# A change to a kernel

A Trainium2 kernel in raw Bass. Each change is traced through the code before it is run; then its result is given, and at the end why.

## The inputs

From the reference program:

~~~python
kernel_name = 'mk_xattn_ffn_d1_seqx_r8_822f3d'
~~~

The reference program's inputs, by name, type and shape:

~~~text
x: float32 [16, 128, 256]
ctx_2048: float32 [16, 128, 256]
L0_xattn_ssm_kernel: float32 [16, 256]
L0_xattn_D: float32 [16]
L0_ffn_w_gate: float32 [256, 8]
L0_ffn_W1: float32 [8, 256, 128]
L0_ffn_b1: float32 [8, 128]
L0_ffn_W2: float32 [8, 128, 256]
L0_ffn_b2: float32 [8, 256]
~~~

## The kernel

This version passes the check below. Parts that the changes do not touch are left out, as marked.

~~~python
from contextlib import ExitStack
import concourse.bass as bass
from concourse import mybir
B, HD, L = 16, 128, 256
H, DH = 16, 8
E, I = 8, 128
P = 128
GB = 4
G = B // GB
NC = L // P
CB = NC * GB
TOK = GB * P
ND = DH // 2 + 1
NPAIR = ND * DH
W = DH + ND - 1
HS = 2
STEPS = H // HS
HALF = H // 2
RING = 4
ZW = 72
EPS = 1e-5
EULER = 2.718281828459045
def block_kernel(nc, x, k_src, toep_src, d_src, wgate, w1, b1t, w2, b2, out):
    F32 = mybir.dt.float32
    F32R = mybir.dt.float32r
    ALU = mybir.AluOpType
    ACT = mybir.ActivationFunctionType
    AX = mybir.AxisListType.X
    ctx = ExitStack()
    with ctx:
        def sb(name, shape, dt=F32):
            return ctx.enter_context(nc.sbuf_tensor(name, shape, dt))
        def pb(name):
            return ctx.enter_context(nc.psum_tensor(name, [P, 512], F32))
        def sem(name):
            return ctx.enter_context(nc.semaphore(name))
# ... lines 37 to 110 left out
        x_in = sem("x_in")
# ... lines 112 to 121 left out
        low_ok = sem("low_ok")
# ... lines 123 to 137 left out
        x2_ok = sem("x2_ok")
# ... lines 139 to 157 left out
        hw_ok = sem("hw_ok")
        hh_ok = sem("hh_ok")
        hl_ok = sem("hl_ok")
        m2_ok = sem("m2_ok")
        out_ok = sem("out_ok")
        MOMENTS = 5
        PARTS = 4
        ROUTE_MAX, ROUTE_SECOND, ROUTE_PAIR = 2, 8, 16
        ROUTE = 25
        def after(eng, s, value):
            if not isinstance(value, int) or value > 0:
                eng.wait_ge(s, value)
        def batches(g, first, n):
            return bass.ds(g * GB + first, n)
# ... lines 172 to 174 left out
        def _(sp):
            def load_k(g, i):
                hs = slice(i * HALF, (i + 1) * HALF)
                src = k_src[bass.ds(g, 1), :, hs].rearrange("g p h n -> p (g h) n")
                sp.dma_start(kx[:, hs].rearrange("p h c b w -> p h (c b w)"), src).then_inc(kx_in[i], 16)
            def next_k(g):
                for i in range(2):
                    sp.wait_ge(kv_ok, g * STEPS + (i + 1) * (STEPS // 2))
                    load_k(g + 1, i)
            def store(n):
                for t in range(GB):
                    sp.wait_ge(out_ok, n * GB + t + 1)
                    sp.dma_start(out[batches(n, t, 1)].rearrange("b p l -> p b l"),
                                 x_sb[:, batches(n, t, 1), :]).then_inc(stored, 16)
            load_k(0, 0)
            sp.dma_start(x_sb[:, 0:GB, :], x[0:GB].rearrange("b p l -> p b l")).then_inc(x0_in, 16)
            sp.dma_start(d_sb[:], d_src).then_inc(d_in, 16)
            for i, s in enumerate(toep_in):
                h0 = i * toep_rows
                sp.dma_start(toep[:, h0:h0 + toep_rows, :], toep_src[:, h0:h0 + toep_rows, :]).then_inc(s, 16)
                if i == 0:
                    load_k(0, 1)
            sp.dma_start(x_sb[:, GB:B, :], x[GB:B].rearrange("b p l -> p b l")).then_inc(x_in, 16)
            for c in range(NC):
                sp.dma_start(w1_raw[:, c], w1[:, c * P:(c + 1) * P].rearrange("e p i -> p e i")).then_inc(w_in, 16)
            sp.dma_start(w2_raw[:], w2.rearrange("e i l -> i e l")).then_inc(w_in, 16)
            sp.dma_start(wg_sb[:], wgate.rearrange("(c p) e -> p c e", p=P)).then_inc(w_in, 16)
            sp.dma_start(b1_sb[:], b1t).then_inc(w_in, 16)
            sp.dma_start(b2_sb[0:E, :], b2).then_inc(w_in, 16)
            sp.dma_start(b2_sb[E:2 * E, :], b2).then_inc(w_in, 16)
            next_k(0)
            with nc.sync.Fori(1, G - 1) as g:
                next_k(g)
                store(g - 1)
            store(G - 2)
            store(G - 1)
            sp.wait_ge(stored, 16 * B)
        WEIGHTS = 7 * 16
        @block.tensor
        def _(pe):
            def product(o, parts, start, stop):
                (ah, al), (bh, bl) = parts
                nc.tensor.matmul(o, ah, bh, start=start, stop=False)
                nc.tensor.matmul(o, ah, bl, start=False, stop=False)
                return nc.tensor.matmul(o, al, bh, start=False, stop=stop)
            def inputs_T(n):
                after(pe, lT_ok, n - 1)
                after(pe, cT_ok, n - 1)
                pe.wait_ge(xn_ok, (n + 1) * GB)
                for c in range(NC):
                    for b in range(GB):
                        t = nc.tensor.transpose(tr_ps[c][:, b * P:(b + 1) * P],
                                                xn[:, b, c * P:(c + 1) * P], ident[:])
                    t.then_inc(xnT_ps, 1)
            def convolve(g, s, first=False):
                pe.wait_ge(kv_ok, g * STEPS + s + 1)
                for hh in range(HS):
                    h = s * HS + hh
                    if first and h % toep_rows == 0:
                        pe.wait_ge(toep_ok, h // toep_rows + 1)
                    after(pe, z_ok, g * H + h - 1)
                    yp, k = y_ps[h % 2], kv[:, s % RING, hh, :]
                    n = GB * NPAIR
                    nc.tensor.matmul(yp[:, 0:2 * n], toep[:, h, 0:P], k, start=True, stop=False)
                    nc.tensor.matmul(yp[:, n:2 * n], toep[:, h, P:2 * P], k[:, 0:n],
                                     start=False, stop=True).then_inc(y_ok, 1)
            def up(n, e):
                if e >= 2:
                    pe.wait_ge(gelu_ok, n * E + e - 1)
                for c in range(NC):
                    t = product(m1_ps[e % 2][:], ((w1h[:, c, e, :], w1l[:, c, e, :]), (xh[:, c, :], xl[:, c, :])),
                                c == 0, c == NC - 1)
                t.then_inc(m1_ok, 1)
            def combine_T(n):
                pe.wait_ge(route, (n + 1) * ROUTE)
                for t in range(GB):
                    last = nc.tensor.transpose(tr_ps[1][0:2 * E, t * P:(t + 1) * P], comb2[:, t, :], ident[:])
                last.then_inc(cT_ps, 1)
            def spread(n, e):
                if e == 0:
                    pe.wait_ge(cT_ok, n + 1)
                elif e >= 2:
                    pe.wait_ge(hw_ok, n * E + e - 1)
                nc.tensor.matmul(ob_ps[e % 2][:], pickr[:, e, :], cT[:], start=True, stop=True).then_inc(cb_ok, 1)
            def down(n, t):
                if t == 0:
                    pe.wait_ge(hh_ok, (n + 1) * E)
                    pe.wait_ge(hl_ok, (n + 1) * E)
                elif t >= 2:
                    pe.wait_ge(out_ok, n * GB + t - 1)
                o = ob_ps[t % 2][:, 0:L]
                tok = slice(t * P, (t + 1) * P)
                for e in range(E):
                    product(o, ((hh[:, e, tok], hl[:, e, tok]), (w2h[:, e, :], w2l[:, e, :])), e == 0, False)
                nc.tensor.matmul(o, cT[:, tok], b2h[:], start=False, stop=False)
                nc.tensor.matmul(o, cT[:, tok], b2l[:], start=False, stop=True).then_inc(m2_ok, 1)
            def attention_T(g, nxt):
                pe.wait_ge(o_ok, (g + 1) * STEPS)
                for p in range(2):
                    if p == 0 and nxt:
                        pe.wait_ge(qx_ok[1], (g + 2) * NC)
                    for bb in range(2):
                        for c in range(NC):
                            t = nc.tensor.transpose(tr_ps[p][:, bb * L + c * P:bb * L + (c + 1) * P],
                                                    o_sb[:, c * GB + 2 * p + bb, :], ident[:])
                    t.then_inc(oT_ps, 1)
            def normed_T(g):
                pe.wait_ge(xn2_ok, (g + 1) * GB)
                for c in range(NC):
                    for b in range(GB):
                        t = nc.tensor.transpose(tr_ps[c][:, b * P:(b + 1) * P],
                                                xn2[:, b, c * P:(c + 1) * P], ident[:])
                    t.then_inc(x2T_ps, 1)
            def logits_T(g):
                pe.wait_ge(xl_ok, (g + 1) * NC)
                for c in range(NC):
                    m = product(tr_ps[0][0:E, :], ((wgh[:, c, :], wgl[:, c, :]), (xh[:, c, :], xl[:, c, :])),
                                c == 0, c == NC - 1)
                m.then_inc(lT_ps, 1)
            def logits(g):
                pe.wait_ge(lT_ok, g + 1)
                for t in range(GB):
                    m = nc.tensor.matmul(tr_ps[1][:, t * E:(t + 1) * E], lT[:, t * P:(t + 1) * P], ident[0:E, 0:E],
                                         start=True, stop=True)
                m.then_inc(logit_ps, 1)
            def up_phase(t, att, exp, nxt):
                n = t - 1
                if att:
                    convolve(t, 4, exp is False)
                if exp:
                    up(n, 0)
                    up(n, 1)
                if att:
                    convolve(t, 5, exp is False)
                if exp:
                    up(n, 2)
                    combine_T(n)
                    spread(n, 0)
                if att:
                    convolve(t, 6, exp is False)
                if exp:
                    up(n, 3)
                    spread(n, 1)
                    up(n, 4)
                    spread(n, 2)
                if att:
                    convolve(t, 7, exp is False)
                if exp:
                    up(n, 5)
                    spread(n, 3)
                    spread(n, 4)
                if nxt:
                    inputs_T(t + 1)
                if exp:
                    up(n, 6)
                    spread(n, 5)
                    up(n, 7)
                    spread(n, 6)
                    spread(n, 7)
            def down_phase(t, tail, exp, nxt):
                n = t - 1
                if nxt:
                    convolve(t + 1, 0, not tail)
                if exp:
                    down(n, 0)
                if tail:
                    attention_T(t, nxt)
                if nxt:
                    convolve(t + 1, 1, not tail)
                if exp:
                    down(n, 1)
                    down(n, 2)
                if tail:
                    normed_T(t)
                if nxt:
                    convolve(t + 1, 2, not tail)
                if tail:
                    if not exp:
                        pe.wait_ge(high_ok, PARTS)
                        pe.wait_ge(low_ok, PARTS)
                        pe.wait_ge(pick_ok, 1)
                    logits_T(t)
                if exp:
                    down(n, 3)
                if tail:
                    logits(t)
                if nxt:
                    convolve(t + 1, 3, not tail)
            pe.wait_ge(consts, 1)
            inputs_T(0)
            down_phase(-1, False, False, True)
            up_phase(0, True, False, True)
            down_phase(0, True, False, True)
            with nc.tensor.Fori(1, G - 1) as t:
                up_phase(t, True, True, True)
                down_phase(t, True, True, True)
            up_phase(G - 1, True, True, False)
            down_phase(G - 1, True, True, False)
            up_phase(G, False, True, False)
            down_phase(G, False, True, False)
        @block.scalar
        def _(act):
            def inputs(n, i):
                after(act, z_ok, (n - 1) * H + (i + 1) * HALF)
                hs = slice(i * HALF, (i + 1) * HALF)
                for c in range(NC):
                    act.wait_ge(xnT_ps, n * NC + c + 1)
                    src = tr_ps[c][:].rearrange("p (b h i) -> p b h i", b=GB, h=H)[:, :, hs, :]
                    d = qx[:, hs, c, :, :].rearrange("p h b w -> p b h w")
                    nc.scalar.copy(d[:, :, :, 0:DH], src)
                    nc.scalar.copy(d[:, :, :, DH:W], src[:, :, :, 0:W - DH]).then_inc(qx_ok[i], 1)
            def norm(g, dst, rs, sh, shift, done):
                act.wait_ge(shift, g + 1)
                for b in range(GB):
                    nc.scalar.activation(dst[:, b, :], x_sb[:, batches(g, b, 1), :].rearrange("p b l -> p (b l)"),
                                         ACT.Identity, bias=sh[:, b:b + 1], scale=rs[:, b:b + 1]).then_inc(done, 1)
            def norm1(n):
                after(act, xnT_ps, n * NC)
                norm(n, xn, rs1, sh1, shift1, xn_ok)
            def normed(g):
                after(act, x2T_ps, g * NC)
                norm(g, xn2, rs2, sh2, shift2, xn2_ok)
                after(act, m1_ok, g * E)
                for c in range(NC):
                    act.wait_ge(x2T_ps, g * NC + c + 1)
                    nc.scalar.copy(xh[:, c, :], tr_ps[c][:]).then_inc(xh_ok, 1)
                act.wait_ge(lT_ps, g + 1)
                nc.scalar.copy(lT[:], tr_ps[0][0:E, :]).then_inc(lT_ok, 1)
            def gelu(n, e):
                act.wait_ge(m1_ok, n * E + e + 1)
                if e >= RING:
                    act.wait_ge(hw_ok, n * E + e - RING + 1)
                nc.scalar.activation(hg[:, e % RING, :], m1_ps[e % 2][:], ACT.Gelu,
                                     bias=b1_sb[:, e:e + 1], scale=1.0).then_inc(gelu_ok, 1)
            def high(n, e):
                act.wait_ge(hw_ok, n * E + e + 1)
                nc.scalar.copy(hh[:, e, :], hw[:, e % RING, :]).then_inc(hh_ok, 1)
            def router(n):
                act.wait_ge(route, n * ROUTE + 2)
                nc.scalar.activation(lexp[:], lsub[:], ACT.Exp).then_inc(lexp_ok, 1)
            def up_phase(t, exp, nxt):
                n = t - 1
                if exp:
                    router(n)
                    gelu(n, 0)
                    gelu(n, 1)
                    gelu(n, 2)
                    gelu(n, 3)
                    high(n, 0)
                if nxt:
                    norm1(t + 1)
                if exp:
                    gelu(n, 4)
                    high(n, 1)
                    high(n, 2)
                    gelu(n, 5)
                    high(n, 3)
                if nxt:
                    inputs(t + 1, 0)
                if exp:
                    high(n, 4)
                    gelu(n, 6)
                    high(n, 5)
                    gelu(n, 7)
                    high(n, 6)
                    high(n, 7)
                if nxt:
                    inputs(t + 1, 1)
            norm1(0)
            inputs(0, 0)
            inputs(0, 1)
            act.wait_ge(w_in, WEIGHTS)
            for dst, src in ((w1h, w1_raw), (w2h, w2_raw), (wgh, wg_sb[:]), (b2h, b2_sb[:])):
                nc.scalar.copy(dst[:], src).then_inc(high_ok, 1)
            up_phase(0, False, True)
            normed(0)
            act.wait_ge(low_ok, PARTS)
            with nc.scalar.Fori(1, G - 1) as t:
                up_phase(t, True, True)
                normed(t)
            up_phase(G - 1, True, False)
            normed(G - 1)
            up_phase(G, True, False)
        @block.vector
        def _(dve):
            def norm(g, st, mo, moments):
                k = [0]
                def step(ins):
                    k[0] += 1
                    ins.then_inc(moments, 1)
                    if k[0] < MOMENTS:
                        dve.wait_ge(moments, g * MOMENTS + k[0])
                for b in range(GB):
                    last = nc.vector.bn_stats(st[:, b, :], x_sb[:, batches(g, b, 1), :].rearrange("p b l -> p (b l)"))
                step(last)
                nc.vector.tensor_tensor(mo[:, 0], st[:, :, 1], st[:, :, 4], ALU.add)
                nc.vector.tensor_tensor(mo[:, 1], st[:, :, 1], st[:, :, 4], ALU.subtract)
                step(nc.vector.tensor_tensor(mo[:, 2], st[:, :, 2], st[:, :, 5], ALU.add))
                nc.vector.tensor_scalar(mo[:, 3], mo[:, 0], -0.5, None, ALU.mult)
                step(nc.vector.scalar_tensor_tensor(mo[:, 4], mo[:, 1], L / 4, mo[:, 1], ALU.mult, ALU.mult))
                step(nc.vector.tensor_tensor(mo[:, 5], mo[:, 4], mo[:, 2], ALU.add))
                step(nc.vector.tensor_scalar(mo[:, 6], mo[:, 5], 1 / L, EPS, ALU.mult, ALU.add))
                assert k[0] == MOMENTS
            def norm1(n):
                norm(n, st1, mo1, moments1)
            def norm2(g):
                norm(g, st2, mo2, moments2)
            def times_q(g, h):
                s, hh_ = h // HS, h % HS
                if h % HALF == 0:
                    dve.wait_ge(qx_ok[h // HALF], (g + 1) * NC)
                if hh_ == 0:
                    after(dve, o_ok, g * STEPS + s - RING + 1)
                dve.wait_ge(y_ok, g * H + h + 1)
                yv = y_ps[h % 2][:, 0:CB * NPAIR].rearrange("p (c d i) -> p c d i", c=CB, d=ND)
                q = qx[:, h, :, :, :].rearrange("p c b w -> p (c b) w")
# ... lines 491 to 499 left out
            def fold(g, s, k):
                if k == 0:
                    dve.wait_ge(z_ok, g * H + (s + 1) * HS)
                else:
                    dve.wait_ge(fold1, g * STEPS + s + 1)
                n = 32 >> k
                zz = z[:, s % RING].rearrange("p h c w -> p (h c) w")
                nc.vector.tensor_tensor(zz[:, :, 0:n], zz[:, :, 0:n], zz[:, :, n:2 * n],
                                        ALU.add).then_inc((fold1, fold2)[k], 1)
            def attend(g, s):
                for k in range(HS):
                    times_q(g, s * HS + k)
                    if s:
                        fold(g, s - 1, k)
            def attend_rest(g):
                for k in range(2):
                    fold(g, STEPS - 1, k)
            def residual(g):
                for p in range(2):
                    dve.wait_ge(oT_ps, g * 2 + p + 1)
                    xs = x_sb[:, batches(g, 2 * p, 2), :]
                    nc.vector.tensor_tensor(xs, xs, tr_ps[p][:].rearrange("p (b l) -> p b l", b=2),
                                            ALU.add).then_inc(x2_ok, 1)
            def stepper(n, done):
                k = [done]
                def step(ins, wait=True):
                    k[0] += 1
                    ins.then_inc(route, 1)
                    if wait:
                        dve.wait_ge(route, n * ROUTE + k[0])
                    return k[0]
                return step
            def wide(ap):
                return bass.AP(tensor=ap.tensor, offset=ap.offset, ap=[*ap.ap[:2], [0, E]])
            def router_max(n):
                step = stepper(n, 0)
                lg = tr_ps[1][:, 0:GB * E].rearrange("p (t e) -> p t e", t=GB)
                dve.wait_ge(logit_ps, n + 1)
                step(nc.vector.reduce_max(lmax[:], lg, AX))
                done = step(nc.vector.tensor_tensor(lsub[:], lg, wide(lmax[:]), ALU.subtract), wait=False)
                assert done == ROUTE_MAX
            def router_top(n):
                step = stepper(n, ROUTE_MAX)
                def first_of(found, oh):
                    step(nc.vector.tensor_tensor(eqr[:], found, rank_sb[:], ALU.mult))
                    step(nc.vector.reduce_max(first[:], eqr[:], AX))
                    step(nc.vector.tensor_tensor(oh, rank_sb[:], wide(first[:]), ALU.is_equal))
                dve.wait_ge(route, n * ROUTE + ROUTE_MAX)
                step(nc.vector.tensor_scalar(eq[:], lsub[:], 0.0, None, ALU.is_equal))
                first_of(eq[:], oh1[:])
                step(nc.vector.scalar_tensor_tensor(rest[:], oh1[:], -3e38, lsub[:], ALU.mult, ALU.add))
                done = step(nc.vector.reduce_max(second[:], rest[:], AX))
                assert done == ROUTE_SECOND
                step(nc.vector.tensor_tensor(eq[:], rest[:], wide(second[:]), ALU.is_equal))
                first_of(eq[:], oh2[:])
                dve.wait_ge(lexp_ok, n + 1)
                step(nc.vector.reduce_sum(lsum[:], lexp[:], AX))
                step(nc.vector.reciprocal(lrec[:], lsum[:]))
                dve.wait_ge(exp2_ok, n + 1)
                step(nc.vector.tensor_tensor(raw2[:], exp2[:], lrec[:], ALU.mult))
                done = step(nc.vector.tensor_tensor(tdif[:], raw2[:], lrec[:], ALU.subtract), wait=False)
                assert done == ROUTE_PAIR
            def router_combine(n):
                step = stepper(n, ROUTE_PAIR)
                dve.wait_ge(texp_ok, n + 1)
                step(nc.vector.tensor_scalar(tden[:], texp[:], 1.0, None, ALU.add))
                step(nc.vector.reciprocal(tw[:, :, 0], tden[:]))
                step(nc.vector.tensor_tensor(tw[:, :, 1], texp[:], tw[:, :, 0], ALU.mult))
                step(nc.vector.tensor_tensor(oh1w[:], oh1[:], wide(tw[:, :, 0]), ALU.mult), wait=False)
                step(nc.vector.tensor_tensor(oh2w[:], oh2[:], wide(tw[:, :, 1]), ALU.mult))
                step(nc.vector.tensor_tensor(comb[:], oh1w[:], oh2w[:], ALU.add))
                step(nc.vector.tensor_copy(combh[:], comb[:]))
                step(nc.vector.tensor_copy(comb2[:, :, 0:E], combh[:].bitcast(F32)), wait=False)
                done = step(nc.vector.tensor_tensor(comb2[:, :, E:2 * E], comb[:], combh[:].bitcast(F32),
                                                    ALU.subtract), wait=False)
                assert done == ROUTE
            def combine(n):
                dve.wait_ge(cT_ps, n + 1)
                nc.vector.tensor_copy(cT[:], tr_ps[1][0:2 * E, :]).then_inc(cT_ok, 1)
            def weigh(n, e):
                dve.wait_ge(gelu_ok, n * E + e + 1)
                dve.wait_ge(cb_ok, n * E + e + 1)
                if e >= RING:
                    dve.wait_ge(hh_ok, n * E + e - RING + 1)
                    dve.wait_ge(hl_ok, n * E + e - RING + 1)
                nc.vector.tensor_tensor(hw[:, e % RING, :], hg[:, e % RING, :], ob_ps[e % 2][:],
                                        ALU.mult).then_inc(hw_ok, 1)
            def lows(g):
                for c in range(NC):
                    dve.wait_ge(xh_ok, g * NC + c + 1)
                    nc.vector.tensor_tensor(xl[:, c, :], tr_ps[c][:], xh[:, c, :].bitcast(F32),
                                            ALU.subtract).then_inc(xl_ok, 1)
            def finish(n, t):
                dve.wait_ge(m2_ok, n * GB + t + 1)
                xs = x_sb[:, batches(n, t, 1), :].rearrange("p b l -> p (b l)")
                nc.vector.tensor_tensor(xs, xs, ob_ps[t % 2][:, 0:L], ALU.add).then_inc(out_ok, 1)
            def up_phase(t, att, exp, nxt):
                n = t - 1
                if exp:
                    router_top(n)
                if att:
                    attend(t, 4)
                if exp:
                    router_combine(n)
                if att:
                    attend(t, 5)
                if exp:
                    combine(n)
                    weigh(n, 0)
                if nxt:
                    norm1(t + 1)
                if att:
                    attend(t, 6)
                if exp:
                    weigh(n, 1)
                    weigh(n, 2)
                if att:
                    attend(t, 7)
                    attend_rest(t)
                if exp:
                    for e in range(3, E):
                        weigh(n, e)
            def down_phase(t, exp, nxt):
                n = t - 1
                if nxt:
                    attend(t + 1, 0)
                residual(t)
                dve.wait_ge(x2_ok, (t + 1) * 2)
                if exp:
                    finish(n, 0)
                norm2(t)
                if nxt:
                    attend(t + 1, 1)
                if exp:
                    finish(n, 1)
                    finish(n, 2)
                lows(t)
                if nxt:
                    attend(t + 1, 2)
                if exp:
                    finish(n, 3)
                router_max(t)
                if nxt:
                    attend(t + 1, 3)
            nc.vector.memset(z[:, :, :, :, NPAIR:ZW], 0.0)
            dve.wait_ge(x0_in, 16)
            norm1(0)
            dve.wait_ge(consts, 1)
            dve.wait_ge(d_in, 16)
            idb = bass.AP(tensor=ident, offset=0, ap=[[P, P], [0, H], [1, P]])
            diag = xn2[:].rearrange("p b l -> p (b l)")
            toep_heads = toep_rows
            for i, s in enumerate(toep_in):
                dwide = bass.AP(tensor=d_sb, offset=i * toep_rows, ap=[[H, P], [1, toep_rows], [0, P]])
                d1 = diag[:, (i % 2) * toep_rows * P:(i % 2 + 1) * toep_rows * P].rearrange("p (h l) -> p h l", l=P)
                idb = bass.AP(tensor=ident, offset=0, ap=[[P, P], [0, toep_rows], [1, P]])
                nc.vector.tensor_tensor(d1, idb, dwide, ALU.mult).then_inc(toep_mul, 1)
                dve.wait_ge(toep_mul, i + 1)
                dve.wait_ge(s, 16)
                hs = slice(i * toep_rows, (i + 1) * toep_rows)
                nc.vector.tensor_tensor(toep[:, hs, 0:P], toep[:, hs, 0:P], d1, ALU.add).then_inc(toep_ok, 1)
            for s in range(STEPS // 2):
                attend(0, s)
            dve.wait_ge(x_in, 16)
            up_phase(0, True, False, True)
            weights = [(w1l, w1_raw, w1h), (w2l, w2_raw, w2h), (wgl, wg_sb[:], wgh), (b2l, b2_sb[:], b2h)]
            for i, (low, full, high) in enumerate(weights):
                dve.wait_ge(high_ok, i + 1)
                nc.vector.tensor_tensor(low[:], full, high[:].bitcast(F32), ALU.subtract).then_inc(low_ok, 1)
            dve.wait_ge(consts, 2)
            nc.vector.tensor_copy(pickr[:], pick[:]).then_inc(pick_ok, 1)
            down_phase(0, False, True)
            with nc.vector.Fori(1, G - 1) as t:
                up_phase(t, True, True, True)
                down_phase(t, True, True)
            up_phase(G - 1, True, True, False)
            down_phase(G - 1, True, False)
            up_phase(G, False, True, False)
            for t in range(GB):
                finish(G - 1, t)
        @block.gpsimd
        def _(pool):
            def rstd(g, mo, rs, sh, moments, rstd_, shift):
                pool.wait_ge(moments, (g + 1) * MOMENTS)
                nc.gpsimd.tensor_tensor(rs[:], mo[:, 6], half[:], ALU.pow).then_inc(rstd_, 1)
                pool.wait_ge(rstd_, g + 1)
                nc.gpsimd.tensor_tensor(sh[:], mo[:, 3], rs[:], ALU.mult).then_inc(shift, 1)
            def rstd_1(n):
                rstd(n, mo1, rs1, sh1, moments1, rstd1, shift1)
            def rstd_2(g):
                rstd(g, mo2, rs2, sh2, moments2, rstd2, shift2)
            def pairs(g, s):
                if s % (STEPS // 2) == 0:
                    pool.wait_ge(kx_in[s * HS // HALF], (g + 1) * 16)
                after(pool, y_ok, g * H + (s - RING + 1) * HS)
                k = kx[:, s * HS:(s + 1) * HS].rearrange("p h c b w -> p (h c b) w")
                near = bass.AP(tensor=k.tensor, offset=k.offset, ap=[*k.ap[:2], [0, ND], [1, DH]])
                far = bass.AP(tensor=k.tensor, offset=k.offset, ap=[*k.ap[:2], [1, ND], [1, DH]])
                dst = kv[:, s % RING].rearrange("p h (c d i) -> p (h c) d i", d=ND, i=DH)
                nc.gpsimd.tensor_tensor(dst, near, far, ALU.mult).then_inc(kv_ok, 1)
            def folds(g, s):
                zz = z[:, s % RING].rearrange("p h c w -> p (h c) w")
                n = g * STEPS + s + 1
                pool.wait_ge(fold2, n)
                nc.gpsimd.tensor_tensor(zz[:, :, 0:8], zz[:, :, 0:8], zz[:, :, 8:16], ALU.add).then_inc(fold3, 1)
                pool.wait_ge(fold3, n)
                if s == 0:
                    after(pool, oT_ps, g * 2)
                dst = o_sb[:, :, s * HS * DH:(s + 1) * HS * DH].rearrange("p c (h j) -> p h c j", h=HS)
                zh = z[:, s % RING]
                nc.gpsimd.tensor_tensor(dst, zh[:, :, :, 0:8], zh[:, :, :, 64:72], ALU.add).then_inc(o_ok, 1)
            def low(n, e):
                pool.wait_ge(hh_ok, n * E + e + 1)
                nc.gpsimd.tensor_tensor(hl[:, e, :], hw[:, e % RING, :], hh[:, e, :].bitcast(F32),
                                        ALU.subtract).then_inc(hl_ok, 1)
            def second_exp(n):
                pool.wait_ge(route, n * ROUTE + ROUTE_SECOND)
                nc.gpsimd.tensor_tensor(exp2[:], euler[:], second[:], ALU.pow).then_inc(exp2_ok, 1)
            def pair_exp(n):
                pool.wait_ge(route, n * ROUTE + ROUTE_PAIR)
                nc.gpsimd.tensor_tensor(texp[:], euler[:], tdif[:], ALU.pow).then_inc(texp_ok, 1)
            def up_phase(t, att, exp, nxt):
                n = t - 1
                if exp:
                    second_exp(n)
                if att:
                    pairs(t, 6)
                if exp:
                    pair_exp(n)
                if att:
                    folds(t, 3)
                    pairs(t, 7)
                    folds(t, 4)
                if nxt:
                    rstd_1(t + 1)
                if exp:
                    low(n, 0)
                if att:
                    folds(t, 5)
                if nxt:
                    pairs(t + 1, 0)
                if exp:
                    low(n, 1)
                    low(n, 2)
                if att:
                    folds(t, 6)
                    folds(t, 7)
                if nxt:
                    pairs(t + 1, 1)
                if exp:
                    for e in range(3, E):
                        low(n, e)
            def down_phase(t, tail, nxt):
                if nxt:
                    pairs(t + 1, 2)
                if tail:
                    rstd_2(t)
                if nxt:
                    pairs(t + 1, 3)
                    folds(t + 1, 0)
                    pairs(t + 1, 4)
                    folds(t + 1, 1)
                    pairs(t + 1, 5)
                    folds(t + 1, 2)
            nc.gpsimd.memset(half[:], -0.5)
            nc.gpsimd.memset(euler[:], EULER)
            nc.gpsimd.memset(ones[:], 1.0).then_inc(fill_ok, 1)
            pool.wait_ge(fill_ok, 1)
            nc.gpsimd.affine_select(ident[:], ones[:], [[-1, P]], compare_op=ALU.is_equal, fill=0.0,
                                    base=0, channel_multiplier=1).then_inc(consts, 1)
            rstd_1(0)
            for s in range(2):
                pairs(0, s)
            nc.gpsimd.iota(rank_sb[:], [[0, GB], [-1, E]], base=E, channel_multiplier=0,
                           allow_small_or_imprecise_dtypes=True)
            nc.gpsimd.memset(pick[:], 0.0).then_inc(fill_ok, 1)
            for r in range(2):
                pool.wait_ge(fill_ok, 2 + r)
                nc.gpsimd.affine_select(pick[:], pick[:], [[-1, E], [0, P]], compare_op=ALU.not_equal, fill=1.0,
                                        base=-r * E, channel_multiplier=1).then_inc((fill_ok, consts)[r], 1)
            down_phase(-1, False, True)
            up_phase(0, True, False, True)
            down_phase(0, True, True)
            with nc.gpsimd.Fori(1, G - 1) as t:
                up_phase(t, True, True, True)
                down_phase(t, True, True)
            up_phase(G - 1, True, True, False)
            down_phase(G - 1, True, False)
            up_phase(G, False, True, False)
def kernel(x, ctx_2048, L0_xattn_ssm_kernel, L0_xattn_D, L0_ffn_w_gate, L0_ffn_W1, L0_ffn_b1, L0_ffn_W2, L0_ffn_b2):
    import numpy as np
    import concourse.bacc as bacc
    from concourse.bass_utils import run_bass_kernel_spmd as run
    nc = bacc.Bacc("TRN2", target_bir_lowering=False, num_devices=1)
    ssm = np.asarray(L0_xattn_ssm_kernel)
    k = np.asarray(ctx_2048).reshape(G, GB, H, DH, NC, P).transpose(0, 5, 2, 4, 1, 3)
    ahead = np.concatenate([np.zeros((H, P), ssm.dtype), ssm], axis=1)
    arrays = {
        "x": np.asarray(x),
        "k": np.concatenate([k, k[..., :W - DH]], axis=-1).reshape(G, P, H, CB * W),
        "ssm": np.stack([ahead[:, P - m:P - m + L] for m in range(P)]),
        "d": np.broadcast_to(np.asarray(L0_xattn_D)[None, :], (P, H)),
        "w_gate": np.asarray(L0_ffn_w_gate),
        "w1": np.asarray(L0_ffn_W1),
        "b1t": np.asarray(L0_ffn_b1).T,
        "w2": np.asarray(L0_ffn_W2),
        "b2": np.asarray(L0_ffn_b2),
    }
    arrays = {name: np.ascontiguousarray(a) for name, a in arrays.items()}
    args = [nc.dram_tensor(name, a.shape, mybir.dt.from_np(a.dtype), kind="ExternalInput").ap()
            for name, a in arrays.items()]
    out = nc.dram_tensor("out", (B, HD, L), mybir.dt.float32, kind="ExternalOutput").ap()
    block_kernel(nc, *args, out)
    r = run(nc, [arrays], core_ids=[0])
    return r.results[0]["out"]
~~~

## The check

Each version is built for the chip and then run in the instruction-level simulator with its race detector on. The run must end, and the outputs must be finite and agree with the reference within bounds. A version can fail by a data race, a semaphore race, a deadlock, NaN or inf, wrong values, a read of memory that it has not written, or a refusal by the build. The simulator fills memory that was never written with NaN and refuses most reads of bytes that still belong to an earlier tile.

## Change 1, to the kernel above

~~~diff
--- before.py
+++ after.py
@@ -258,13 +258,14 @@
                 nc.tensor.matmul(ob_ps[e % 2][:], pickr[:, e, :], cT[:], start=True, stop=True).then_inc(cb_ok, 1)
             def down(n, t):
                 if t == 0:
-                    pe.wait_ge(hh_ok, (n + 1) * E)
-                    pe.wait_ge(hl_ok, (n + 1) * E)
+                    pe.wait_ge(hw_ok, n * E + E - 1)
                 elif t >= 2:
                     pe.wait_ge(out_ok, n * GB + t - 1)
                 o = ob_ps[t % 2][:, 0:L]
                 tok = slice(t * P, (t + 1) * P)
                 for e in range(E):
+                    if t == 0:
+                        pe.wait_ge(hl_ok, n * E + e + 1)
                     product(o, ((hh[:, e, tok], hl[:, e, tok]), (w2h[:, e, :], w2l[:, e, :])), e == 0, False)
                 nc.tensor.matmul(o, cT[:, tok], b2h[:], start=False, stop=False)
                 nc.tensor.matmul(o, cT[:, tok], b2l[:], start=False, stop=True).then_inc(m2_ok, 1)
@@ -297,81 +298,79 @@
                     m = nc.tensor.matmul(tr_ps[1][:, t * E:(t + 1) * E], lT[:, t * P:(t + 1) * P], ident[0:E, 0:E],
                                          start=True, stop=True)
                 m.then_inc(logit_ps, 1)
-            def up_phase(t, att, exp, nxt):
+            def iteration(t, prev, tail, nxt):
                 n = t - 1
-                if att:
-                    convolve(t, 4, exp is False)
-                if exp:
-                    up(n, 0)
-                    up(n, 1)
-                if att:
-                    convolve(t, 5, exp is False)
-                if exp:
-                    up(n, 2)
-                    combine_T(n)
-                    spread(n, 0)
-                if att:
-                    convolve(t, 6, exp is False)
-                if exp:
+                if prev:
                     up(n, 3)
-                    spread(n, 1)
+                if tail and nxt:
+                    inputs_T(t + 1)
+                if prev:
+                    spread(n, 2)
+                if tail:
+                    convolve(t, 6, not prev)
+                if prev:
                     up(n, 4)
-                    spread(n, 2)
-                if att:
-                    convolve(t, 7, exp is False)
-                if exp:
+                    spread(n, 3)
                     up(n, 5)
-                    spread(n, 3)
+                if tail:
+                    convolve(t, 7, not prev)
+                if prev:
                     spread(n, 4)
-                if nxt:
-                    inputs_T(t + 1)
-                if exp:
                     up(n, 6)
                     spread(n, 5)
                     up(n, 7)
+                if tail:
+                    attention_T(t, nxt)
+                if prev:
                     spread(n, 6)
+                if nxt:
+                    convolve(t + 1, 0, not tail)
+                if prev:
                     spread(n, 7)
-            def down_phase(t, tail, exp, nxt):
-                n = t - 1
-                if nxt:
-                    convolve(t + 1, 0, not tail)
-                if exp:
+                if nxt:
+                    convolve(t + 1, 1, not tail)
+                if tail:
+                    normed_T(t)
+                if prev:
                     down(n, 0)
                 if tail:
-                    attention_T(t, nxt)
-                if nxt:
-                    convolve(t + 1, 1, not tail)
-                if exp:
-                    down(n, 1)
-                    down(n, 2)
-                if tail:
-                    normed_T(t)
-                if nxt:
-                    convolve(t + 1, 2, not tail)
-                if tail:
-                    if not exp:
+                    if not prev:
                         pe.wait_ge(high_ok, PARTS)
                         pe.wait_ge(low_ok, PARTS)
                         pe.wait_ge(pick_ok, 1)
                     logits_T(t)
-                if exp:
+                if nxt:
+                    convolve(t + 1, 2, not tail)
+                if tail:
+                    logits(t)
+                if prev:
+                    down(n, 1)
+                if nxt:
+                    convolve(t + 1, 3, not tail)
+                if prev:
+                    down(n, 2)
                     down(n, 3)
                 if tail:
-                    logits(t)
-                if nxt:
-                    convolve(t + 1, 3, not tail)
+                    up(t, 0)
+                if nxt:
+                    convolve(t + 1, 4, not tail)
+                if tail:
+                    up(t, 1)
+                    combine_T(t)
+                    spread(t, 0)
+                    up(t, 2)
+                if nxt:
+                    convolve(t + 1, 5, not tail)
+                if tail:
+                    spread(t, 1)
             pe.wait_ge(consts, 1)
             inputs_T(0)
-            down_phase(-1, False, False, True)
-            up_phase(0, True, False, True)
-            down_phase(0, True, False, True)
+            iteration(-1, False, False, True)
+            iteration(0, False, True, True)
             with nc.tensor.Fori(1, G - 1) as t:
-                up_phase(t, True, True, True)
-                down_phase(t, True, True, True)
-            up_phase(G - 1, True, True, False)
-            down_phase(G - 1, True, True, False)
-            up_phase(G, False, True, False)
-            down_phase(G, False, True, False)
+                iteration(t, True, True, True)
+            iteration(G - 1, True, True, False)
+            iteration(G, True, False, False)
         @block.scalar
         def _(act):
             def inputs(n, i):
@@ -412,49 +411,43 @@
             def router(n):
                 act.wait_ge(route, n * ROUTE + 2)
                 nc.scalar.activation(lexp[:], lsub[:], ACT.Exp).then_inc(lexp_ok, 1)
-            def up_phase(t, exp, nxt):
+            def iteration(t, prev, tail, nxt):
                 n = t - 1
-                if exp:
-                    router(n)
-                    gelu(n, 0)
-                    gelu(n, 1)
-                    gelu(n, 2)
-                    gelu(n, 3)
-                    high(n, 0)
                 if nxt:
                     norm1(t + 1)
-                if exp:
+                if prev:
                     gelu(n, 4)
-                    high(n, 1)
                     high(n, 2)
+                if nxt:
+                    inputs(t + 1, 0)
+                if prev:
                     gelu(n, 5)
                     high(n, 3)
-                if nxt:
-                    inputs(t + 1, 0)
-                if exp:
-                    high(n, 4)
                     gelu(n, 6)
-                    high(n, 5)
                     gelu(n, 7)
-                    high(n, 6)
-                    high(n, 7)
                 if nxt:
                     inputs(t + 1, 1)
+                if prev:
+                    for e in range(4, E):
+                        high(n, e)
+                if tail:
+                    normed(t)
+                    router(t)
+                    for e in range(RING):
+                        gelu(t, e)
+                    high(t, 0)
+                    high(t, 1)
             norm1(0)
             inputs(0, 0)
             inputs(0, 1)
             act.wait_ge(w_in, WEIGHTS)
             for dst, src in ((w1h, w1_raw), (w2h, w2_raw), (wgh, wg_sb[:]), (b2h, b2_sb[:])):
                 nc.scalar.copy(dst[:], src).then_inc(high_ok, 1)
-            up_phase(0, False, True)
-            normed(0)
-            act.wait_ge(low_ok, PARTS)
+            iteration(0, False, True, True)
             with nc.scalar.Fori(1, G - 1) as t:
-                up_phase(t, True, True)
-                normed(t)
-            up_phase(G - 1, True, False)
-            normed(G - 1)
-            up_phase(G, True, False)
+                iteration(t, True, True, True)
+            iteration(G - 1, True, True, False)
+            iteration(G, True, False, False)
         @block.vector
         def _(dve):
             def norm(g, st, mo, moments):
@@ -593,54 +586,61 @@
                 dve.wait_ge(m2_ok, n * GB + t + 1)
                 xs = x_sb[:, batches(n, t, 1), :].rearrange("p b l -> p (b l)")
                 nc.vector.tensor_tensor(xs, xs, ob_ps[t % 2][:, 0:L], ALU.add).then_inc(out_ok, 1)
-            def up_phase(t, att, exp, nxt):
+            def iteration(t, prev, tail, nxt):
                 n = t - 1
-                if exp:
-                    router_top(n)
-                if att:
-                    attend(t, 4)
-                if exp:
-                    router_combine(n)
-                if att:
-                    attend(t, 5)
-                if exp:
-                    combine(n)
-                    weigh(n, 0)
-                if nxt:
-                    norm1(t + 1)
-                if att:
+                if tail:
+                    if nxt:
+                        norm1(t + 1)
                     attend(t, 6)
-                if exp:
-                    weigh(n, 1)
+                if prev:
                     weigh(n, 2)
-                if att:
+                    weigh(n, 3)
+                if tail:
                     attend(t, 7)
                     attend_rest(t)
-                if exp:
-                    for e in range(3, E):
-                        weigh(n, e)
-            def down_phase(t, exp, nxt):
-                n = t - 1
+                if prev:
+                    weigh(n, 4)
+                    weigh(n, 5)
+                if tail:
+                    residual(t)
+                    dve.wait_ge(x2_ok, (t + 1) * 2)
+                if prev:
+                    weigh(n, 6)
+                if tail:
+                    norm2(t)
+                if prev:
+                    weigh(n, 7)
                 if nxt:
                     attend(t + 1, 0)
-                residual(t)
-                dve.wait_ge(x2_ok, (t + 1) * 2)
-                if exp:
+                    attend(t + 1, 1)
+                if tail:
+                    lows(t)
+                if prev:
                     finish(n, 0)
-                norm2(t)
-                if nxt:
-                    attend(t + 1, 1)
-                if exp:
+                if nxt:
+                    attend(t + 1, 2)
+                if tail:
+                    router_max(t)
+                if prev:
                     finish(n, 1)
+                if tail:
+                    router_top(t)
+                if nxt:
+                    attend(t + 1, 3)
+                if prev:
                     finish(n, 2)
-                lows(t)
-                if nxt:
-                    attend(t + 1, 2)
-                if exp:
                     finish(n, 3)
-                router_max(t)
-                if nxt:
-                    attend(t + 1, 3)
+                if tail:
+                    router_combine(t)
+                if nxt:
+                    attend(t + 1, 4)
+                if tail:
+                    combine(t)
+                    weigh(t, 0)
+                if nxt:
+                    attend(t + 1, 5)
+                if tail:
+                    weigh(t, 1)
             nc.vector.memset(z[:, :, :, :, NPAIR:ZW], 0.0)
             dve.wait_ge(x0_in, 16)
             norm1(0)
@@ -658,25 +658,19 @@
                 dve.wait_ge(s, 16)
                 hs = slice(i * toep_rows, (i + 1) * toep_rows)
                 nc.vector.tensor_tensor(toep[:, hs, 0:P], toep[:, hs, 0:P], d1, ALU.add).then_inc(toep_ok, 1)
-            for s in range(STEPS // 2):
-                attend(0, s)
-            dve.wait_ge(x_in, 16)
-            up_phase(0, True, False, True)
+            iteration(-1, False, False, True)
             weights = [(w1l, w1_raw, w1h), (w2l, w2_raw, w2h), (wgl, wg_sb[:], wgh), (b2l, b2_sb[:], b2h)]
             for i, (low, full, high) in enumerate(weights):
                 dve.wait_ge(high_ok, i + 1)
                 nc.vector.tensor_tensor(low[:], full, high[:].bitcast(F32), ALU.subtract).then_inc(low_ok, 1)
             dve.wait_ge(consts, 2)
             nc.vector.tensor_copy(pickr[:], pick[:]).then_inc(pick_ok, 1)
-            down_phase(0, False, True)
+            dve.wait_ge(x_in, 16)
+            iteration(0, False, True, True)
             with nc.vector.Fori(1, G - 1) as t:
-                up_phase(t, True, True, True)
-                down_phase(t, True, True)
-            up_phase(G - 1, True, True, False)
-            down_phase(G - 1, True, False)
-            up_phase(G, False, True, False)
-            for t in range(GB):
-                finish(G - 1, t)
+                iteration(t, True, True, True)
+            iteration(G - 1, True, True, False)
+            iteration(G, True, False, False)
         @block.gpsimd
         def _(pool):
             def rstd(g, mo, rs, sh, moments, rstd_, shift):
@@ -718,49 +712,55 @@
             def pair_exp(n):
                 pool.wait_ge(route, n * ROUTE + ROUTE_PAIR)
                 nc.gpsimd.tensor_tensor(texp[:], euler[:], tdif[:], ALU.pow).then_inc(texp_ok, 1)
-            def up_phase(t, att, exp, nxt):
+            def iteration(t, prev, tail, nxt):
                 n = t - 1
-                if exp:
-                    second_exp(n)
-                if att:
-                    pairs(t, 6)
-                if exp:
-                    pair_exp(n)
-                if att:
-                    folds(t, 3)
-                    pairs(t, 7)
-                    folds(t, 4)
-                if nxt:
+                if tail and nxt:
                     rstd_1(t + 1)
-                if exp:
-                    low(n, 0)
-                if att:
+                if prev:
+                    low(n, 2)
+                if tail:
                     folds(t, 5)
-                if nxt:
-                    pairs(t + 1, 0)
-                if exp:
-                    low(n, 1)
-                    low(n, 2)
-                if att:
+                    if nxt:
+                        pairs(t + 1, 0)
+                if prev:
+                    low(n, 3)
+                if tail:
                     folds(t, 6)
                     folds(t, 7)
-                if nxt:
-                    pairs(t + 1, 1)
-                if exp:
-                    for e in range(3, E):
-                        low(n, e)
-            def down_phase(t, tail, nxt):
+                    if nxt:
+                        pairs(t + 1, 1)
+                if prev:
+                    low(n, 4)
+                    low(n, 5)
                 if nxt:
                     pairs(t + 1, 2)
                 if tail:
                     rstd_2(t)
+                if prev:
+                    low(n, 6)
+                    low(n, 7)
                 if nxt:
                     pairs(t + 1, 3)
                     folds(t + 1, 0)
                     pairs(t + 1, 4)
                     folds(t + 1, 1)
+                if tail:
+                    second_exp(t)
+                if nxt:
                     pairs(t + 1, 5)
                     folds(t + 1, 2)
+                if tail:
+                    pair_exp(t)
+                if nxt:
+                    pairs(t + 1, 6)
+                    folds(t + 1, 3)
+                if tail:
+                    low(t, 0)
+                if nxt:
+                    pairs(t + 1, 7)
+                    folds(t + 1, 4)
+                if tail:
+                    low(t, 1)
             nc.gpsimd.memset(half[:], -0.5)
             nc.gpsimd.memset(euler[:], EULER)
             nc.gpsimd.memset(ones[:], 1.0).then_inc(fill_ok, 1)
@@ -777,15 +777,12 @@
                 pool.wait_ge(fill_ok, 2 + r)
                 nc.gpsimd.affine_select(pick[:], pick[:], [[-1, E], [0, P]], compare_op=ALU.not_equal, fill=1.0,
                                         base=-r * E, channel_multiplier=1).then_inc((fill_ok, consts)[r], 1)
-            down_phase(-1, False, True)
-            up_phase(0, True, False, True)
-            down_phase(0, True, True)
+            iteration(-1, False, False, True)
+            iteration(0, False, True, True)
             with nc.gpsimd.Fori(1, G - 1) as t:
-                up_phase(t, True, True, True)
-                down_phase(t, True, True)
-            up_phase(G - 1, True, True, False)
-            down_phase(G - 1, True, False)
-            up_phase(G, False, True, False)
+                iteration(t, True, True, True)
+            iteration(G - 1, True, True, False)
+            iteration(G, True, False, False)
 def kernel(x, ctx_2048, L0_xattn_ssm_kernel, L0_xattn_D, L0_ffn_w_gate, L0_ffn_W1, L0_ffn_b1, L0_ffn_W2, L0_ffn_b2):
     import numpy as np
     import concourse.bacc as bacc
~~~

### Trace

1. The hunks, in order.
- Hunk 1, `down`: at `t == 0` the waits on `hh_ok` and `hl_ok` at `(n + 1) * E` become `hw_ok >= n*E + E - 1` plus a per-expert `hl_ok` wait. Touches `hh`, `hl`, `ob_ps[0]`.
- Hunk 2, TensorE order: one `iteration`; touches `tr_ps`, `y_ps`, `m1_ps`, `ob_ps`, `cT`, `xh`, `xl`.
- Hunk 3, ScalarE order: one `iteration`; `act.wait_ge(low_ok, PARTS)` is removed; `high(t, 0)`, `high(t, 1)` move into the tail.
- Hunk 4, VectorE order: one `iteration`.
- Hunk 5, VectorE prologue: `attend(0, 0..5)`, then weight lows, then `x_in`.
- Hunks 6 and 7, GpSimd order and prologue.
Constants: G=4, E=8, H=16, STEPS=8, HS=2, HALF=8, RING=4, NC=2, GB=4. Part of `times_q` is not printed, including the `z_ok` increment.

2. Hunk 1. Does `down(n, 0)` write `ob_ps[0]` while `weigh` reads it? The last even expert is 6; `weigh(n, 6)` raises `hw_ok` to 8n+7, the value waited for. Are `hh` and `hl` ready? `low` waits `hh_ok >= n*E + e + 1` before incrementing `hl_ok`, so the `hl_ok` wait covers both. `down(n, 1)` writes `ob_ps[1]`, read by `weigh(n, 7)`; `down(n, 0)` at e=7 waited `hl_ok >= 8n+8`, which follows `high(n, 7)`, which waited `hw_ok >= 8n+8`. Both banks are safe.

3. `inputs_T(t + 1)` now sits at the start of the iteration. For n=1: waits `lT_ok >= 0` and `cT_ok >= 0` are dropped by `after`, `xn_ok >= 8` stays. It overwrites `tr_ps[0..1]`, read by ScalarE's `inputs(0, *)`. ScalarE issues `norm1(1)` after those copies, and TensorE has passed `convolve(0, 5)`, whose `z_ok >= 10` follows `times_q(0, 8)` and its `qx_ok[1] >= 2`. For n=2: `cT_ok >= 1` orders it after `combine(0)`, the last reader of `tr_ps[1]`; `lT_ok >= 1` after the copy out of `tr_ps[0]`. Ordered.

4. Does `attention_T(t)` collide with `inputs(t + 1, 1)`? It waits `qx_ok[1] >= (g + 2) * NC`. Cycle test for t=1: ScalarE reaches `inputs(2, 1)` after `gelu(0, 7)`, needing `m1_ok >= 8`; `up(0, 7)` precedes `attention_T(1)` on TensorE. `gelu(0, 7)` needs `hw_ok >= 4`, `weigh(0, 3)`, needing `spread(0, 3)`, issued early. `inputs(2, 1)` needs `z_ok >= 32`, from `attend(1, 7)`, after `weigh(0, 3)`. No cycle there.

5. Start-of-iteration chain, t=1. TensorE `up(0, 3)` needs `gelu_ok >= 2`, met in the previous tail. ScalarE's previous tail holds `gelu(0, 3)`, which needs `m1_ok >= 4`, i.e. `up(0, 3)` in TensorE's next iteration, then `high(0, 0)`, `high(0, 1)`. TensorE reaches `up(0, 3)` after `convolve(1, 5)` and `spread(0, 1)`. `convolve(1, 5)` needs `kv_ok >= 14`, `pairs(1, 5)`, which GpSimd issues before `low(0, 0)`. So TensorE does not depend on `high(0, 0)`. `inputs_T(2)` needs `norm1(2)` on ScalarE after `high(0, 1)` (`hw_ok >= 2`, `weigh(0, 1)`), and `rstd_1(2)` on GpSimd after `low(0, 1)`. `weigh(0, 1)` needs `spread(0, 1)` and `attend(1, 5)`, both earlier. `pairs(1, 7)` needs `kx_in` already met and `y_ok >= 16 + 8`. The chain resolves.

6. Middle of iteration 1. VectorE `attend(1, 6)` precedes `weigh(0, 2)`; it needs `convolve(1, 6)`, after `spread(0, 2)`, which waits only `hw_ok >= 1`. `spread(0, 3)` waits `hw_ok >= 2`. `up(0, 5)` needs `gelu(0, 3)`. `up(0, 6)` needs `gelu(0, 4)`; `up(0, 7)` needs `gelu(0, 5)`, after `inputs(2, 0)` with `z_ok >= 24`, met earlier. `weigh(0, 4)` needs `hl_ok >= 1`; `weigh(0, 5)` `hl_ok >= 2`. `attention_T(1)` needs `o_ok >= 16`, `folds(1, 7)`, after `low(0, 3)`, needing `high(0, 3)`, after `gelu(0, 5)`. All reachable. `weigh(0, 6)` needs `spread(0, 6)` after `attention_T`, and VectorE puts `residual(1)` first. `rstd_2(1)` follows `low(0, 5)`, needing `high(0, 5)` after `inputs(2, 1)`. No wait is left unmet.

7. Ring on `hg`: `gelu(t, 0..3)` carry no `hw_ok` wait. Slot 3 was read by `weigh(n, 7)`; ScalarE has passed `high(n, 7)`'s wait `hw_ok >= 8n+8` first. Closed by that wait.

8. `hh[:, 0]` overwritten by `high(t, 0)` while `down(t - 1, *)` reads it? `high(t, 0)` waits `weigh(t, 0)`, which waits `cb_ok` from `spread(t, 0)`, a matmul issued after `down(n, 3)`. The Trainium skill's page "TensorE: Matmul & The Clock Gate" states that matmuls start and end in program order, so the reads are finished. `cT` is rewritten by `combine(t)` after `cT_ps`, from `combine_T(t)`, also after `down(n, 3)`.

9. `spread(t, 0)` writes `ob_ps[0]`, last read by `finish(n, 2)`. It waits `cT_ok >= t+1` from `combine(t)`, which VectorE issues after `finish(n, 3)` and the self-waits of `router_combine`. `spread(t, 1)` into `ob_ps[1]` comes after that same wait. The order holds through VectorE.

10. `normed_T(t)` writes `tr_ps` after `residual(t)`: `xn2_ok` follows `shift2`, `moments2`, and `dve.wait_ge(x2_ok, ...)`. `logits_T` waits `xl_ok >= 2t+2`. `logits` writes `tr_ps[1]` after that. `combine_T` waits `route >= 25(t+1)`. `xh` rewrite waits `m1_ok >= 8g`; `xl` follows through `xh_ok`. `m1_ps[0]` in `up(t, 0)` was read by `gelu(n, 6)`; the chain `lT_ok` from ScalarE covers it.

11. Removed `low_ok` wait on ScalarE. VectorE's weight lows read `w1_raw`, `w2_raw`, `wg_sb[:]`, `b2_sb[:]`. The first two are passed without `[:]`; their definitions are not printed. In the new order the lows precede VectorE's `norm1(1)`, so ScalarE's `norm1(1)` (via `shift1`) and everything later follows them. Whatever the wait guarded on ScalarE in the tail is ordered by that `shift1` wait. GpSimd's `low(0, 0)` is later still. `b1_sb` is covered by `w_in`.

12. Prologue. VectorE runs `attend(0, 0..5)`, GpSimd `pairs(0, 2..7)` and `folds(0, 0..4)`. `times_q` at s=4 waits `o_ok >= 1`, at s=5 `o_ok >= 2`; `folds(0, 4)` needs `fold(0, 4)` inside `attend(0, 5)`. `toep_ok` waits keep `first=True` for steps 0–5 (`not tail`) and 6–7 (`not prev`). `diag` aliases `xn2`, written by ScalarE much later. `pairs(t+1, 0)` waits `kx_in[0]`, loaded after `kv_ok >= 8t+4`.

13. `xn` and router scratch. `norm1(n)` waits `xnT_ps >= 2n`. `lsub` rewrite by `router_max(t)` follows `lexp_ok` of group t-1. `comb2` rewrite follows `cT_ps`. Last trips: iteration 3 has no `nxt`; iteration 4 ends with `finish(3, 3)`, `out_ok` 16, matching `store`.

14. Weighing. No deadlock cycle or unordered access was found on the printed lines. The riskiest new access is `down(n, 0)` into `ob_ps[0]`, closed by `pe.wait_ge(hw_ok, n * E + E - 1)`, with `spread(t, 0)` behind `cT_ok` next. The residual risk is a race in the many transitive orderings. The forecast is a pass.

Verdict before the run: it passes the check (chance of passing: 70 in 100).

### Result

The version passed the check.

## Why change 1 passed

A near version failed with a data race:

~~~text
PsumBankConflict: PSUM bank conflict (core 0): DVE READ(ob_ps0) and the earlier PE WRITE(ob_ps0) both use PSUM bank 4, partitions 0-31, and nothing orders them: the earlier instruction is PE instruction #820 and engine DVE is only synchronized with PE instructions through #815.
Prior Instruction I-1031 :  PE Matmult wait:S[hl_ok]>=26 out=[dt.float32@ob_ps0_set:[[512, 128], [1, 256]]] in=[dt.float32r@w2h_set+256:[[2048, 128], [1, 256]], dt.float32r@hh_set+512:[[4096, 128], [1, 128]]] start_tensor_calc=False stop_tensor_calc=False tile_size=(128, 128) tile_position=(0, 0) 
[cut]
~~~

From that version to this one:

~~~diff
--- before.py
+++ after.py
@@ -258,5 +258,7 @@
                 nc.tensor.matmul(ob_ps[e % 2][:], pickr[:, e, :], cT[:], start=True, stop=True).then_inc(cb_ok, 1)
             def down(n, t):
-                if t >= 2:
+                if t == 0:
+                    pe.wait_ge(hw_ok, n * E + E - 1)
+                elif t >= 2:
                     pe.wait_ge(out_ok, n * GB + t - 1)
                 o = ob_ps[t % 2][:, 0:L]
~~~

The weakest place is `down(n, 0)`. It writes `ob_ps[0]`, the bank that `weigh(n, 6)` reads on VectorE. In the old kernel, `hl_ok >= (n + 1) * E` covered this read through `low`, `high` and `hw_ok`. The new per-expert wait starts at 8n+1 and does not cover it. The line that keeps the order is `pe.wait_ge(hw_ok, n * E + E - 1)`: 8n+7 is the increment of `weigh(n, 6)`.

The near version lacks that line. Its message names I-1031, waiting on `hl_ok>=26`, which is n=3, e=1 (24+1+1), with `hh_set+512` and `w2h_set+256`. That is `iteration(G, True, False, False)`, where `down(3, 0)` directly follows `spread(3, 7)`. That spread waits `hw_ok >= 30`, which covers `weigh(3, 5)` and no later.

The reader is `weigh(3, 6)`, the one VectorE read of `ob_ps[0]` left unordered there: `weigh(3, 4)` is covered by the wait `hw_ok >= 29` of `spread(3, 6)`, and `finish(3, 0)` waits on `m2_ok`. #815 fits `spread(3, 6)`, followed by `spread(3, 7)`, three products for e=0, and #820. Earlier trips are likely covered by `normed_T`, whose `xn2_ok` chain runs through `norm2` after `weigh(n, 6)`.

The rule comes from the Trainium skill, "PSUM — Partial Sum Buffer": two engines on one bank and quadrant at once raise a collision error and corrupt reads. The message agrees with it. On a chip: not run.

The trace in hindsight. Step 2 decided it: it matched `weigh(n, 6)` to `hw_ok` = 8n+7, the line whose absence broke the near version. It did not single out the last trip, n=3, where that wait has no `normed_T` ahead of it. Steps 3, 4 and 6 counted `z_ok` as one increment per `times_q`, a left-out line. Step 11 guessed what the removed `low_ok` wait guarded, since `w1_raw` and `w2_raw` are not printed. The pass settles, for the simulator, that doubt and step 14's doubt about transitive orderings.

To carry over. When one wait for a whole group is split into finer per-item waits, list what else the coarse wait covered, such as the last reader of the PSUM bank about to be overwritten. Check it in the final trip too, where the neighbouring stages and their waits drop out.
